# A change to a kernel

A Trainium2 kernel in Tile for eight cores. Each change is traced through the code before it is run; then its result is given, and at the end why.

## The inputs

From the reference program:

~~~python
kernel_name = 'mk_prb_d1_jaxref_r8_42e1d9'
~~~

The reference program's inputs, by name, type and shape, before any split over the cores:

~~~text
L0_attn_hidden_states: bfloat16 [1, 1024, 512]
L0_attn_in_proj_w: bfloat16 [18560, 512]
L0_attn_conv_w: bfloat16 [10240, 1, 4]
L0_attn_conv_b: bfloat16 [10240]
L0_attn_dt_bias: bfloat16 [128]
L0_attn_A_log: bfloat16 [128]
L0_attn_D: bfloat16 [128]
L0_attn_norm_w: bfloat16 [8192]
L0_attn_out_proj_w: bfloat16 [512, 8192]
L0_ffn_weight: bfloat16 [512, 512]
L0_ffn_bias: bfloat16 [512]
L0_ffn_weight_scale: bfloat16 [512, 16, 1]
L0_ffn_weight_zp: bfloat16 [512, 16, 1]
~~~

## The kernel

This version passes the check below.

~~~python
from contextlib import ExitStack
import numpy as np
import concourse.bass as bass
import concourse.tile as tile
from concourse import mybir
F32 = mybir.dt.float32
BF = mybir.dt.bfloat16
ALU = mybir.AluOpType
ACT = mybir.ActivationFunctionType
S, HID, NH, HD, CH = 1024, 512, 16, 64, 1024
NC = 8
PRE = "L0_attn_"
GROUPS = [list(range(8))]
C8 = ("core_a", "core_b", "hbm")
MAGIC = 12582912.0
def input_shard_spec():
    return {
        "L0_attn_dt_bias": (C8,),
        "L0_attn_A_log": (C8,),
        "L0_attn_D": (C8,),
        "L0_attn_norm_w": (C8,),
        "L0_attn_out_proj_w": (None, C8),
        "L0_ffn_weight": (None, C8),
        "L0_ffn_weight_scale": (None, C8, None),
        "L0_ffn_weight_zp": (None, C8, None),
    }
def _tables():
    p = np.arange(128)
    q = p % 32
    s, hp = q // 4, q % 4
    i = np.arange(128)
    f = np.zeros((128, 12 + 128 * 3 + 64), np.float32)
    f[:, 0] = (s == 0) | (s == 3)
    f[:, 1] = (s == 1) | (s == 4)
    f[:, 2] = (s == 2) | (s == 5)
    f[:, 3] = s == 0
    for k in range(4):
        step = (hp == k) * 1.0 - (hp == k - 1) * 1.0
        f[:, 4 + k] = step * (s < 3)
        f[:, 8 + k] = step * ((s >= 3) & (s < 6))
    f[:, 12:140] = p[:, None] == i
    f[:, 140:268] = p[:, None] <= i
    f[:, 268:396] = p[:, None] > i
    f[:, 396:460] = (p % 64)[:, None] == np.arange(64)
    return f
def kernel(tc, ins, outs):
    nc = tc.nc
    out = outs[0]
    x_d = ins[PRE + "hidden_states"][0]
    w_d = ins[PRE + "in_proj_w"]
    cw_d = ins[PRE + "conv_w"]
    cb_d = ins[PRE + "conv_b"]
    dtb_d = ins[PRE + "dt_bias"]
    al_d = ins[PRE + "A_log"]
    D_d = ins[PRE + "D"]
    nw_d = ins[PRE + "norm_w"]
    wo_d = ins[PRE + "out_proj_w"]
    fw_d = ins["L0_ffn_weight"]
    fb_d = ins["L0_ffn_bias"]
    fs_d = ins["L0_ffn_weight_scale"]
    fz_d = ins["L0_ffn_weight_zp"]
    pid = nc.partition_id()
    v, g, sc, te, sy = nc.vector, nc.gpsimd, nc.scalar, nc.tensor, nc.sync
    ET = mybir.EngineType
    ALL = {ET.PE, ET.Activation, ET.DVE, ET.Pool, ET.SP}
    tab_d = nc.inline_tensor(_tables(), "tab")
    ea_d = nc.dram_tensor("ea_scratch", [NC, NH, 128], BF)
    with ExitStack() as es:
        es.enter_context(tc.manual_schedule(engines=ALL))
        cp = es.enter_context(tc.sbuf_pool(name="const", bufs=1))
        pp = es.enter_context(tc.psum_pool(name="ps", bufs=4))
        ps1 = ExitStack()
        pe_ = ps1.enter_context(tc.psum_pool(name="pse", bufs=1))
        e1 = ExitStack()
        ep = e1.enter_context(tc.sbuf_pool(name="early", bufs=1))
        x_sb = ep.tile([128, NC, HID], BF, name="x_sb")
        WT = cp.tile([128, 4, 2320], BF, name="WT")
        WoT = cp.tile([128, 8, 512], BF, name="WoT")
        tab = ep.tile([128, 460], F32, name="tab_sb")
        dtb = ep.tile([128, 16], BF, name="dtb")
        alog = ep.tile([128, 16], BF, name="alog")
        Dbc = ep.tile([128, 16], BF, name="Dbc")
        cw = ep.tile([128, 10, 4], BF, name="cw")
        cb = ep.tile([128, 2], BF, name="cb")
        nw = ep.tile([128, 8], BF, name="nw")
        cbz = cp.tile([128, 512], BF, name="cbz")
        xr = ep.tile([128, NC, 64], BF, name="xr")
        fw = ep.tile([128, 4, 64], BF, name="fw")
        fs = ep.tile([128, 4, 2], BF, name="fs")
        fz = ep.tile([128, 4, 2], BF, name="fz")
        fb = ep.tile([65, 512], BF, name="fb")
        U = cp.tile([128, 10, S + 4], BF, name="U")
        adup = ep.tile([128, NC, 128], F32, name="adup")
        ldup = ep.tile([128, NC, 128], F32, name="ldup")
        nhalf = cp.tile([128, NC], F32, name="nhalf")
        cwf = cw_d[:, 0, :]
        for c in range(0, 8, 2):
            sy.dma_start(out=x_sb[:, c, :], in_=x_d[c * 128 : (c + 1) * 128, :])
            sc.dma_start(out=x_sb[:, c + 1, :], in_=x_d[(c + 1) * 128 : (c + 2) * 128, :])
        sc.dma_start(out=tab[:], in_=tab_d[:])
        sc.preload_act_table_set("natural_log_exp_and_others")
        sy.dma_start_transpose(out=WT[:, :, 0:16], in_=w_d[bass.ds(pid * 16 + 18432, 16), :])
        sy.dma_start_transpose(out=WT[:, :, 16:144], in_=w_d[bass.ds(pid * 128 + 16384, 128), :])
        sy.dma_start_transpose(out=WT[:, :, 144:272], in_=w_d[bass.ds(pid * 128 + 17408, 128), :])
        sy.dma_start(out=dtb[:], in_=dtb_d[:].partition_broadcast(128))
        sy.dma_start(out=alog[:], in_=al_d[:].partition_broadcast(128))
        for t in range(2):
            sy.dma_start_transpose(out=WT[:, :, 272 + 512 * t : 784 + 512 * t], in_=w_d[bass.ds(pid * 1024 + 8192 + 512 * t, 512), :])
        sy.dma_start(out=cw[:, 0:8, :], in_=cwf[bass.ds(pid * 1024, 1024), :].rearrange("(t p) k -> p t k", p=128))
        sy.dma_start(out=cw[:, 8, :], in_=cwf[bass.ds(pid * 128 + 8192, 128), :])
        sy.dma_start(out=cw[:, 9, :], in_=cwf[bass.ds(pid * 128 + 9216, 128), :])
        sy.dma_start(out=cb[:, 0:1], in_=cb_d[bass.ds(pid * 128 + 8192, 128)].rearrange("(p o) -> p o", o=1))
        sy.dma_start(out=cb[:, 1:2], in_=cb_d[bass.ds(pid * 128 + 9216, 128)].rearrange("(p o) -> p o", o=1))
        sy.dma_start(out=xr[:], in_=x_d[:, bass.ds(pid * 64, 64)].rearrange("(c p) k -> p c k", p=128))
        sy.dma_start(out=fw[:], in_=fw_d[:, :].rearrange("(t p) k -> p t k", p=128))
        sy.dma_start(out=fs[:], in_=fs_d[:, :, 0].rearrange("(t p) k -> p t k", p=128))
        sy.dma_start(out=fz[:], in_=fz_d[:, :, 0].rearrange("(t p) k -> p t k", p=128))
        sy.dma_start(out=fb[64:65, :], in_=fb_d[:].rearrange("(o n) -> o n", o=1))
        sy.dma_start(out=Dbc[:], in_=D_d[:].partition_broadcast(128))
        sy.dma_start(out=nw[:], in_=nw_d[:].rearrange("(t p) -> p t", p=128))
        g.memset(cbz[:], 0.0)
        g.memset(adup[:], 0.0)
        g.memset(ldup[:], 0.0)
        cbx = cb_d[bass.ds(pid * 1024, 1024)].rearrange("(t r k) -> r t k", r=2, k=64)
        for r in range(2):
            sy.dma_start(out=cbz[64 * r : 64 * r + 1, :].rearrange("p (t k) -> p t k", k=64), in_=cbx[r : r + 1])
        sy.dma_start_transpose(out=WT[:, :, 1296:2320], in_=w_d[bass.ds(pid * 1024, 1024), :])
        sy.dma_start_transpose(out=WoT[:], in_=wo_d[:, :])
        idf, trif, slow, id64 = tab[:, 12:140], tab[:, 140:268], tab[:, 268:396], tab[:, 396:460]
        idb = cp.tile([128, 128], BF, name="idb")
        id64b = ep.tile([128, 64], BF, name="id64b")
        selA = ep.tile([128, 4, 128], BF, name="selA")
        selB = ep.tile([128, 4, 128], BF, name="selB")
        maskneg = ep.tile([128, 128], BF, name="maskneg")
        ones_col = cp.tile([128, 1], BF, name="ones_col")
        ones_blk = cp.tile([128, 128], BF, name="ones_blk")
        onesf = ep.tile([128, 128], F32, name="onesf")
        v.memset(nhalf[:], -0.5)
        v.memset(onesf[:], 1.0)
        v.memset(ones_col[:], 1.0)
        v.memset(ones_blk[:], 1.0)
        xnT = cp.tile([128, 4, S], BF, name="xnT")
        mv = ep.tile([128, NC, 2], F32, name="mv")
        rs = ep.tile([128, NC], F32, name="rs")
        ve = ep.tile([128, NC], F32, name="ve")
        Aneg = ep.tile([128, 16], F32, name="Aneg")
        def stats(c):
            st = ep.tile([128, 6], F32, name="st", bufs=4)
            v.bn_stats(st[:], x_sb[:, c, :])
            v.bn_aggr(mv[:, c, :], st[:])
        def rstds(a, b):
            v.tensor_scalar(ve[:, a:b], mv[:, a:b, 1], 1e-5, None, ALU.add)
            g.tensor_tensor(rs[:, a:b], ve[:, a:b], nhalf[:, a:b], ALU.pow)
        def norm(c):
            xn = ep.tile([128, HID], BF, name="xn", bufs=3)
            v.tensor_scalar(xn[:], x_sb[:, c, :], mv[:, c, 0:1], rs[:, c : c + 1], ALU.subtract, ALU.mult)
            pt = pp.tile([128, 4, 128], BF, name="pt", tag="mm")
            for k in range(4):
                te.transpose(pt[:, k, :], xn[:, k * 128 : (k + 1) * 128], idb[:])
            sc.copy(xnT[:, :, c * 128 : (c + 1) * 128], pt[:])
        for c in range(3):
            stats(c)
        rstds(0, 3)
        for c in range(3, 6):
            stats(c)
        v.tensor_copy(idb[:], idf)
        for c in range(0, 2):
            norm(c)
        rstds(3, 6)
        norm(2)
        for c in range(6, 8):
            stats(c)
        rstds(6, 8)
        for c in range(3, 8):
            norm(c)
        sc.activation(Aneg[:], alog[:], ACT.Exp)
        g.tensor_copy(selA[:], tab[:, 4:8].unsqueeze(2).to_broadcast([128, 4, 128]))
        g.tensor_copy(selB[:], tab[:, 8:12].unsqueeze(2).to_broadcast([128, 4, 128]))
        g.memset(U[:, :, 0:4], 0.0)
        cols = [272 + 128 * t for t in range(8)] + [16, 144]
        def inproj(half, t, eng):
            pu = pp.tile([128, 512], F32, name="pu", tag="mm")
            for k in range(4):
                te.matmul(pu[:], WT[:, k, cols[t] : cols[t] + 128], xnT[:, k, half * 512 : half * 512 + 512], start=k == 0, stop=k == 3)
            o = U[:, t, 4 + half * 512 : 4 + half * 512 + 512]
            if eng == "a":
                sc.copy(o, pu[:])
            else:
                v.tensor_copy(o, pu[:])
        pdt = pp.tile([128, NC, 16], F32, name="pdt", tag="mm")
        for c in range(NC):
            for k in range(4):
                te.matmul(pdt[:, c, :], xnT[:, k, c * 128 : (c + 1) * 128], WT[:, k, 0:16], start=k == 0 and c == 0, stop=k == 3 and c == NC - 1)
        u = ep.tile([128, NC, 16], F32, name="u")
        dt = ep.tile([128, NC, 16], F32, name="dt")
        lnd = ep.tile([128, NC, 16], F32, name="lnd")
        a = ep.tile([128, NC, 16], F32, name="a")
        b16 = [128, NC, 16]
        adv = adup[:].rearrange("p c (r q) -> p c r q", r=4)
        ldv = ldup[:].rearrange("p c (r q) -> p c r q", r=4)
        av = a[:].rearrange("p c (r q) -> p c r q", r=4)
        lv = lnd[:].rearrange("p c (r q) -> p c r q", r=4)
        v.tensor_tensor(u[:], pdt[:], dtb[:].unsqueeze(1).to_broadcast(b16), ALU.add)
        v.scalar_tensor_tensor(dt[:], u[:], -1.0, u[:], ALU.mult, ALU.min)
        sc.activation(dt[:], dt[:], ACT.Exp)
        sc.activation(dt[:], dt[:], ACT.Ln, bias=1.0)
        inproj(0, 8, "a")
        v.scalar_tensor_tensor(dt[:], u[:], 0.0, dt[:], ALU.max, ALU.add)
        v.tensor_scalar(lnd[:], dt[:], 1e-19, None, ALU.max)
        v.scalar_tensor_tensor(a[:], dt[:], -1.0, Aneg[:].unsqueeze(1).to_broadcast(b16), ALU.mult, ALU.mult)
        sc.activation(lnd[:], lnd[:], ACT.Ln)
        for s in range(3):
            v.tensor_copy(adv[:, :, :, 4 * s : 4 * s + 4], av)
            g.tensor_copy(ldv[:, :, :, 4 * s + 12 : 4 * s + 16], lv)
        for s in range(3, 6):
            v.tensor_scalar(adv[:, :, :, 4 * s : 4 * s + 4], av, -1.0, None, ALU.mult)
        for t in [9, 0, 1, 2]:
            inproj(0, t, "a")
        hi = ep.tile([128, S], BF, name="hi")
        mid = ep.tile([128, S], BF, name="mid")
        R = ep.tile([128, S], BF, name="R")
        eA = ep.tile([128, S], BF, name="eA")
        v.tensor_scalar(maskneg[:], slow, -1e30, None, ALU.mult)
        def vrows(half):
            hs = slice(half * 512, half * 512 + 512)
            pv = pp.tile([128, 4, 128], F32, name="pv", tag="mm")
            for q in range(4):
                c = half * 4 + q
                te.matmul(pv[:, q, :], adup[:, c, :], trif, start=q == 0, stop=False)
                te.matmul(pv[:, q, :], ldup[:, c, :], idf, start=False, stop=q == 3)
            pvf = pv[:].rearrange("p a b -> p (a b)")
            r1 = ep.tile([128, 512], F32, name="r1", bufs=2)
            sc.activation(eA[:, hs], pvf, ACT.Exp, scale=tab[:, 3:4])
            v.tensor_copy(hi[:, hs], pvf)
            v.tensor_tensor(r1[:], pvf, hi[:, hs], ALU.subtract)
            v.tensor_copy(mid[:, hs], r1[:])
            v.tensor_tensor(r1[:], r1[:], mid[:, hs], ALU.subtract)
            v.tensor_scalar(r1[:], r1[:], tab[:, 2:3], None, ALU.mult)
            v.scalar_tensor_tensor(r1[:], mid[:, hs], tab[:, 1:2], r1[:], ALU.mult, ALU.add)
            v.scalar_tensor_tensor(R[:, hs], hi[:, hs], tab[:, 0:1], r1[:], ALU.mult, ALU.add)
        vrows(0)
        for t in [3, 4]:
            inproj(0, t, "a")
        vrows(1)
        for r in range(4):
            sy.dma_start(
                out=ea_d[:, 4 * r : 4 * r + 4, :].rearrange("c h i -> h c i"),
                in_=eA[32 * r : 32 * r + 4, :].rearrange("p (c i) -> p c i", c=NC),
            )
        for t in [5, 6]:
            inproj(0, t, "a")
        pw = pp.tile([128, 2, 128], F32, name="pw", tag="mm")
        af = a[:].rearrange("p c h -> p (c h)")
        wdec = ep.tile([128, NC, 16], F32, name="wdec")
        wd = cp.tile([128, NC, 16], BF, name="wd")
        decay = cp.tile([128, NC, 16], BF, name="decay")
        def chunkdecay():
            te.matmul(pw[:, 0, :], slow, af, start=True, stop=False)
            te.matmul(pw[:, 1, :], onesf[:], af, start=False, stop=True)
            v.tensor_tensor(wdec[:].rearrange("p c h -> p (c h)"), pw[:, 0, :], lnd[:].rearrange("p c h -> p (c h)"), ALU.add)
            sc.activation(wd[:], wdec[:], ACT.Exp)
            sc.activation(decay[:].rearrange("p c h -> p (c h)"), pw[:, 1, :], ACT.Exp)
        E = cp.tile([128, NC, 16, 128], BF, name="E")
        pEs = {}
        def estep(half, hp):
            if hp == 0:
                pEs[half] = pe_.tile([128, 4, 4, 128], F32, name="pE")
                for r in range(4):
                    te.matmul(pEs[half][:, r], idb[:], maskneg[:].unsqueeze(1).to_broadcast([128, 4, 128]), start=True, stop=False)
            pE = pEs[half]
            for r in range(4):
                rr = slice(32 * r, 32 * r + 32)
                te.matmul(pE[:, r].rearrange("p a b -> p (a b)"), selA[rr, hp, :], R[rr, half * 512 : half * 512 + 512], start=False, stop=False, skip_group_check=hp > 0)
            for q in range(4):
                c = half * 4 + q
                for r in range(4):
                    rr = slice(32 * r, 32 * r + 32)
                    te.matmul(pE[:, r, q, :], R[rr, c * 128 : c * 128 + 128], selB[rr, hp, :], start=False, stop=hp == 0 and q == 3, skip_group_check=hp > 0)
            sc.activation(E[:, half * 4 : half * 4 + 4, hp::4, :].rearrange("p q r i -> p r q i"), pE[:], ACT.Exp)
        cbf = cp.tile([128, 2], F32, name="cbf")
        nwf = ep.tile([128, 8], F32, name="nwf")
        diag = cp.tile([128, 8, 4, 64], BF, name="diag")
        diagB = cp.tile([128, 2, 4, 128], BF, name="diagB")
        DI = cp.tile([128, 16, 128], BF, name="DI")
        d1, d2 = [128, 8, 128], [128, 32, 64]
        rfs = ep.tile([128, 4, 2], F32, name="rfs")
        q32 = ep.tile([128, 4, 2, 32], F32, name="q32")
        dq = ep.tile([128, 4, 64], BF, name="dq")
        v.reciprocal(rfs[:], fs[:])
        b3 = [128, 8, 32]
        q3 = q32[:].rearrange("p t a b -> p (t a) b")
        fs3 = fs[:].rearrange("p t a -> p (t a)").unsqueeze(2).to_broadcast(b3)
        fz3 = fz[:].rearrange("p t a -> p (t a)").unsqueeze(2).to_broadcast(b3)
        rf3 = rfs[:].rearrange("p t a -> p (t a)").unsqueeze(2).to_broadcast(b3)
        xrT = ep.tile([65, S], BF, name="xrT")
        dqT = ep.tile([65, 512], BF, name="dqT")
        xrn = ep.tile([128, NC, 64], BF, name="xrn")
        b64 = [128, NC, 64]
        g.tensor_tensor(xrn[:], xr[:], mv[:, :, 0:1].to_broadcast(b64), ALU.subtract)
        g.tensor_tensor(xrn[:], xrn[:], rs[:].unsqueeze(2).to_broadcast(b64), ALU.mult)
        g.memset(xrT[64:65, :], 1.0)
        g.tensor_tensor(q3, fw[:].rearrange("p t (a b) -> p (t a) b", a=2), rf3, ALU.mult)
        g.tensor_tensor(q3, q3, fz3, ALU.add)
        g.tensor_scalar(q3, q3, MAGIC, None, ALU.add)
        g.tensor_scalar(q3, q3, -MAGIC, 0.0, ALU.add, ALU.max)
        g.tensor_scalar(q3, q3, 15.0, None, ALU.min)
        g.tensor_tensor(q3, q3, fz3, ALU.subtract)
        g.tensor_tensor(dq[:].rearrange("p t (a b) -> p (t a) b", a=2), q3, fs3, ALU.mult)
        g.tensor_copy(id64b[:], id64)
        g.tensor_tensor(
            DI[:], idb[:].unsqueeze(1).to_broadcast([128, 16, 128]), Dbc[:].unsqueeze(2).to_broadcast([128, 16, 128]), ALU.mult)
        pre = cp.tile([128, NC, 512], BF, name="pre")
        def ffn_t():
            pq = pp.tile([64, 4, 128], BF, name="pq", tag="mm")
            for t in range(4):
                te.transpose(pq[:, t, :], dq[:, t, :], idb[:])
            v.tensor_copy(dqT[0:64, :], pq[:].rearrange("p a b -> p (a b)"))
            v.tensor_scalar(dqT[64:65, :], fb[64:65, :], 0.125, None, ALU.mult)
            pr = pp.tile([64, NC, 128], BF, name="pr", tag="mm")
            for c in range(NC):
                te.transpose(pr[:, c, :], xrn[:, c, :], idb[:])
            v.tensor_copy(xrT[0:64, :], pr[:].rearrange("p a b -> p (a b)"))
        def ffn(c):
            pf = pp.tile([128, 512], F32, name="pf", tag="mm")
            te.matmul(pf[:], xrT[:, c * 128 : c * 128 + 128], dqT[:], start=True, stop=True)
            v.scalar_tensor_tensor(pre[:, c, :], x_sb[:, c, :], 0.125, pf[:], ALU.mult, ALU.add)
        estep(0, 0)
        chunkdecay()
        v.tensor_copy(cbf[:], cb[:])
        v.tensor_copy(nwf[:], nw[:])
        inproj(0, 7, "v")
        inproj(1, 8, "v")
        estep(0, 1)
        v.tensor_tensor(
            diagB[:].rearrange("p t k i -> p (t k) i"), idb[:].unsqueeze(1).to_broadcast(d1),
            cw[:, 8:10, :].rearrange("p t k -> p (t k)").unsqueeze(2).to_broadcast(d1), ALU.mult)
        inproj(1, 9, "v")
        inproj(1, 0, "v")
        estep(0, 2)
        inproj(1, 1, "v")
        inproj(1, 2, "v")
        estep(0, 3)
        v.tensor_tensor(
            diag[:].rearrange("p t k i -> p (t k) i"), id64b[:].unsqueeze(1).to_broadcast(d2),
            cw[:, 0:8, :].rearrange("p t k -> p (t k)").unsqueeze(2).to_broadcast(d2), ALU.mult)
        inproj(1, 3, "v")
        ffn_t()
        estep(1, 0)
        inproj(1, 4, "v")
        inproj(1, 5, "v")
        estep(1, 1)
        inproj(1, 6, "v")
        inproj(1, 7, "v")
        estep(1, 2)
        for c in range(8):
            ffn(c)
        for t in range(8):
            v.tensor_scalar(WoT[:, t, :], WoT[:, t, :], nwf[:, t : t + 1], None, ALU.mult)
        estep(1, 3)
        e1.close()
        ps1.close()
        py = es.enter_context(tc.psum_pool(name="psy", bufs=2, reuse_waits="tile"))
        sp = es.enter_context(tc.sbuf_pool(name="scan", bufs=2, reuse_waits="tile"))
        BT = cp.tile([128, S], BF, name="BT")
        CT = cp.tile([128, S], BF, name="CT")
        Bk = cp.tile([128, NC, 128], BF, name="Bk")
        sz = cp.tile([128, 8, S], BF, name="sz")
        Xs, Ms, Mos, ebs, xsds, ygs, sqs, yps, ms_ = {}, {}, {}, {}, {}, {}, {}, {}, {}
        St = {0: None}
        groups = [(0, 1, 2, 3), (4, 5, 6), (7,)]
        def loadeb(c):
            if 0 < c < NC:
                ebs[c] = sp.tile([128, 16, 128], BF, name="eb")
                sy.dma_start(out=ebs[c][:], in_=ea_d[c].partition_broadcast(128))
        def convbc(q):
            qs = slice(q * 256, q * 256 + 256)
            for tb, dst in ((0, BT), (1, CT)):
                pc = pp.tile([128, 256], F32, name="pc", tag="mm")
                for k in range(4):
                    te.matmul(pc[:], diagB[:, tb, k, :], U[:, 8 + tb, q * 256 + k + 1 : q * 256 + k + 257], start=k == 0, stop=k == 3)
                sc.activation(dst[:, qs], pc[:], ACT.Silu, bias=cbf[:, tb : tb + 1])
        def bk(q):
            pb = pp.tile([128, 2, 128], BF, name="pb", tag="mm")
            for e in range(2):
                te.transpose(pb[:, e, :], BT[:, q * 256 + e * 128 : q * 256 + e * 128 + 128], idb[:])
            v.tensor_copy(Bk[:, 2 * q : 2 * q + 2, :], pb[:])
        def convx(c):
            pc = py.tile([128, 2, 8, 64], F32, name="pcx", tag="cv", bufs=1)
            for r in range(2):
                rr = slice(64 * r, 64 * r + 64)
                te.matmul(pc[:, r].rearrange("p a b -> p (a b)"), ones_blk[rr, :], cbz[rr, :], start=True, stop=False)
            for t in range(8):
                for k in range(4):
                    for r in range(2):
                        rr = slice(64 * r, 64 * r + 64)
                        te.matmul(pc[:, r, t, :], U[rr, t, c * 128 + k + 1 : c * 128 + k + 129], diag[rr, t, k, :], start=False, stop=k == 3 and t == 7)
            X = sp.tile([128, 8, 2, 64], BF, name="X", bufs=3)
            sc.activation(X[:].rearrange("p t r k -> p r t k"), pc[:], ACT.Silu)
            Xs[c] = X[:].rearrange("p t r k -> p (t r) k")
        def gate(q, t2):
            qs = slice(q * 256, q * 256 + 256)
            pz = pp.tile([128, 2, 256], F32, name="pz", tag="mm")
            for e in range(2):
                t = 2 * t2 + e
                for k in range(4):
                    te.matmul(pz[:, e, :], WT[:, k, 1296 + t * 128 : 1424 + t * 128], xnT[:, k, qs], start=k == 0 and e == 0, stop=k == 3 and e == 1)
            sc.activation(sz[:, 2 * t2 : 2 * t2 + 2, qs], pz[:], ACT.Silu)
        def xdecay(c):
            if c < NC - 1:
                xsds[c] = sp.tile([128, 16, 64], BF, name="xsd")
                g.tensor_tensor(xsds[c][:], Xs[c], wd[:, c].unsqueeze(2).to_broadcast([128, 16, 64]), ALU.mult)
        def mix(c):
            cs = slice(c * 128, c * 128 + 128)
            pg = pp.tile([128, 128], F32, name="pg", tag="mm")
            te.matmul(pg[:], BT[:, cs], CT[:, cs], start=True, stop=True)
            Gm = sp.tile([128, 128], BF, name="Gm")
            v.tensor_copy(Gm[:], pg[:])
            Ms[c] = sp.tile([128, 16, 128], BF, name="M")
            v.tensor_tensor(Ms[c][:], E[:, c], Gm[:].unsqueeze(1).to_broadcast([128, 16, 128]), ALU.mult)
        def mixo(c):
            Mos[c] = sp.tile([128, 16, 128], BF, name="Mo")
            v.tensor_tensor(Mos[c][:], ebs[c][:], CT[:, c * 128 : c * 128 + 128].unsqueeze(1).to_broadcast([128, 16, 128]), ALU.mult)
        def ymm(c):
            cs = slice(c * 128, c * 128 + 128)
            X, yg = Xs[c], sp.tile([128, 8, 128], BF, name="yg")
            ygs[c] = yg
            nm = 3 if c > 0 else 2
            for b in range(2):
                ps = py.tile([128, 4, 128], F32, name="psy", tag="y")
                for q in range(4):
                    for m in range(nm):
                        for e in range(2):
                            h = b * 8 + q * 2 + e
                            o = ps[64 * e : 64 * e + 64, q, :]
                            lhs = St[c][:, h, :] if m == 2 else X[:, h, :]
                            rhs = (Ms[c], DI, None)[m][:, h, :] if m < 2 else Mos[c][:, h, :]
                            te.matmul(o, lhs, rhs, start=q == 0 and m == 0, stop=q == 3 and m == nm - 1)
                v.tensor_tensor(yg[:, 4 * b : 4 * b + 4, :], ps[:], sz[:, 4 * b : 4 * b + 4, cs], ALU.mult)
            sqs[c] = sp.tile([128, 8, 128], BF, name="sq")
            sc.activation(sqs[c][:], yg[:], ACT.Square)
        def sdecay(c):
            if 0 < c < NC - 1:
                Sd = sp.tile([128, 16, 64], BF, name="Sd")
                g.tensor_tensor(Sd[:], St[c][:], decay[:, c].unsqueeze(2).to_broadcast([128, 16, 64]), ALU.mult)
                return Sd
        def state(c, Sd):
            if c == NC - 1:
                return
            Sn = sp.tile([128, 16, 64], BF, name="Sn")
            for b in range(2):
                pst = pp.tile([128, 8, 64], F32, name="pst", tag="mm")
                te.matmul(pst[:].rearrange("p a b -> p (a b)"), Bk[:, c, :], xsds[c][:, 8 * b : 8 * b + 8, :].rearrange("p a b -> p (a b)"), start=True, stop=True)
                if c > 0:
                    v.tensor_tensor(Sn[:, 8 * b : 8 * b + 8, :], pst[:], Sd[:, 8 * b : 8 * b + 8, :], ALU.add)
                else:
                    v.tensor_copy(Sn[:, 8 * b : 8 * b + 8, :], pst[:])
            St[c + 1] = Sn
        def norms(c):
            pss = pp.tile([128, 1], F32, name="pss", tag="mm")
            for t in range(8):
                te.matmul(pss[:], sqs[c][:, t, :], ones_col[:], start=t == 0, stop=t == 7)
            rstd = sp.tile([128, 1], F32, name="rstd")
            v.tensor_scalar(rstd[:], pss[:], 1.0 / 1024, 1e-5, ALU.mult, ALU.add)
            g.tensor_tensor(rstd[:], rstd[:], nhalf[:, 0:1], ALU.pow)
            ms_[c] = rstd
        def proj(c):
            po = pp.tile([128, 512], F32, name="po", tag="mm")
            for t in range(8):
                te.matmul(po[:], ygs[c][:, t, :], WoT[:, t, :], start=t == 0, stop=t == 7)
            return po
        def proj_out(c, po):
            gi = [i for i in range(3) if c in groups[i]][0]
            if c == groups[gi][0]:
                yps[gi] = sp.tile([128, len(groups[gi]), 512], BF, name="yp%d" % gi, bufs=1)
            v.scalar_tensor_tensor(yps[gi][:, c - groups[gi][0], :], po[:], ms_[c][:], pre[:, c, :], ALU.mult, ALU.add)
        def exchange(gi):
            yp, n, c0 = yps[gi], len(groups[gi]), groups[gi][0]
            red = sp.tile([128, 64 * n], BF, name="red%d" % gi, bufs=1)
            fin = sp.tile([128, 8, 64 * n], BF, name="fin%d" % gi, bufs=1)
            with tc.collective(replica_groups=GROUPS, sems=2, shared_outs=[red[:], fin[:]], shared_ins=[yp[:]]) as cc:
                inc = cc.remote_dma_broadcast_einops(
                    red[:], yp[:].rearrange("p c (s k) -> p (c s) k", k=64).rearrange("p (s c) k -> p s (c k)", s=8), remote_sem=cc.sems[0], reduce="R p S f -> S p f", op=ALU.add)
                cc.wait_inc(cc.sems[0], inc, acquire=[red[:]], acquire_for_writing=[yp[:]])
                inc = cc.remote_dma_broadcast_einops(
                    fin[:], red[:], remote_sem=cc.sems[1], repeat="R p f -> S p R f")
                cc.wait_inc(cc.sems[1], inc, acquire=[fin[:]])
            fv = fin[:].rearrange("p r f -> p (r f)").rearrange("p (c k) -> p c k", c=n)
            for i in range(n):
                c = c0 + i
                sy.dma_start(out=out[0, c * 128 : c * 128 + 128, :], in_=fv[:, i, :])
        loadeb(1)
        loadeb(2)
        convbc(0)
        convx(0)
        xdecay(0)
        for t2 in range(2):
            gate(0, t2)
        mix(0)
        bk(0)
        convx(1)
        for t2 in range(2, 4):
            gate(0, t2)
        for c in range(NC):
            q, e = c // 2 + 1, c % 2
            if c > 0:
                norms(c - 1)
            Sd = sdecay(c)
            if c + 1 < NC:
                xdecay(c + 1)
                mix(c + 1)
            ymm(c)
            state(c, Sd)
            if c > 0:
                po = proj(c - 1)
            if c + 1 < NC:
                mixo(c + 1)
                loadeb(c + 3)
            if c > 0:
                proj_out(c - 1, po)
            if q < 4:
                if e == 0:
                    convbc(q)
                convx(c + 2)
                for t2 in range(2 * e, 2 * e + 2):
                    gate(q, t2)
                if e == 0:
                    bk(q)
            for gi in range(2):
                if c - 1 == groups[gi][-1]:
                    exchange(gi)
        norms(NC - 1)
        proj_out(NC - 1, proj(NC - 1))
        exchange(2)
~~~

## The check

Each version is built for the chip and then run in the instruction-level simulator with its race detector on. The run must end, and the outputs must be finite and agree with the reference within bounds. A version can fail by a data race, a semaphore race, a deadlock, NaN or inf, wrong values, a read of memory that it has not written, or a refusal by the build. The simulator fills memory that was never written with NaN and refuses most reads of bytes that still belong to an earlier tile. Tile gives a tile its slot at its first write; tiles of one tag take their slots in the order in which the code first writes them, while other ready work may be reordered; a deadlock over slots is found when the kernel is built.

## Change 1, to the kernel above

~~~diff
--- before.py
+++ after.py
@@ -1,5 +1,6 @@
 from contextlib import ExitStack
 import numpy as np
+import ml_dtypes
 import concourse.bass as bass
 import concourse.tile as tile
 from concourse import mybir
@@ -29,10 +30,9 @@
     q = p % 32
     s, hp = q // 4, q % 4
     i = np.arange(128)
-    f = np.zeros((128, 12 + 128 * 3 + 64), np.float32)
-    f[:, 0] = (s == 0) | (s == 3)
-    f[:, 1] = (s == 1) | (s == 4)
-    f[:, 2] = (s == 2) | (s == 5)
+    f = np.zeros((128, 12 + 128 * 3 + 32), np.float32)
+    f[:, 0] = -1.0 * ((s != 0) & (s != 3))
+    f[:, 2] = -1.0 * ((s == 2) | (s == 5))
     f[:, 3] = s == 0
     for k in range(4):
         step = (hp == k) * 1.0 - (hp == k - 1) * 1.0
@@ -41,7 +41,7 @@
     f[:, 12:140] = p[:, None] == i
     f[:, 140:268] = p[:, None] <= i
     f[:, 268:396] = p[:, None] > i
-    f[:, 396:460] = (p % 64)[:, None] == np.arange(64)
+    f[:, 396:428] = (p % 32)[:, None] == np.arange(32)
     return f
 def kernel(tc, ins, outs):
     nc = tc.nc
@@ -64,6 +64,7 @@
     ET = mybir.EngineType
     ALL = {ET.PE, ET.Activation, ET.DVE, ET.Pool, ET.SP}
     tab_d = nc.inline_tensor(_tables(), "tab")
+    eye_d = nc.inline_tensor(np.eye(128).astype(ml_dtypes.bfloat16), "eye")
     ea_d = nc.dram_tensor("ea_scratch", [NC, NH, 128], BF)
     with ExitStack() as es:
         es.enter_context(tc.manual_schedule(engines=ALL))
@@ -76,7 +77,7 @@
         x_sb = ep.tile([128, NC, HID], BF, name="x_sb")
         WT = cp.tile([128, 4, 2320], BF, name="WT")
         WoT = cp.tile([128, 8, 512], BF, name="WoT")
-        tab = ep.tile([128, 460], F32, name="tab_sb")
+        tab = ep.tile([128, 428], F32, name="tab_sb")
         dtb = ep.tile([128, 16], BF, name="dtb")
         alog = ep.tile([128, 16], BF, name="alog")
         Dbc = ep.tile([128, 16], BF, name="Dbc")
@@ -94,16 +95,19 @@
         ldup = ep.tile([128, NC, 128], F32, name="ldup")
         nhalf = cp.tile([128, NC], F32, name="nhalf")
         cwf = cw_d[:, 0, :]
-        for c in range(0, 8, 2):
+        idb = cp.tile([128, 128], BF, name="idb")
+        sc.dma_start(out=idb[:], in_=eye_d[:])
+        for c in range(2):
             sy.dma_start(out=x_sb[:, c, :], in_=x_d[c * 128 : (c + 1) * 128, :])
-            sc.dma_start(out=x_sb[:, c + 1, :], in_=x_d[(c + 1) * 128 : (c + 2) * 128, :])
-        sc.dma_start(out=tab[:], in_=tab_d[:])
+        for c in range(2, 8, 2):
+            sy.dma_start(out=x_sb[:, c : c + 2, :], in_=x_d[c * 128 : (c + 2) * 128, :].rearrange("(c p) k -> p c k", p=128))
         sc.preload_act_table_set("natural_log_exp_and_others")
-        sy.dma_start_transpose(out=WT[:, :, 0:16], in_=w_d[bass.ds(pid * 16 + 18432, 16), :])
         sy.dma_start_transpose(out=WT[:, :, 16:144], in_=w_d[bass.ds(pid * 128 + 16384, 128), :])
         sy.dma_start_transpose(out=WT[:, :, 144:272], in_=w_d[bass.ds(pid * 128 + 17408, 128), :])
-        sy.dma_start(out=dtb[:], in_=dtb_d[:].partition_broadcast(128))
-        sy.dma_start(out=alog[:], in_=al_d[:].partition_broadcast(128))
+        sy.dma_start_transpose(out=WT[:, :, 0:16], in_=w_d[bass.ds(pid * 16 + 18432, 16), :])
+        sy.dma_start(out=tab[:], in_=tab_d[:])
+        sc.dma_start(out=dtb[:], in_=dtb_d[:].partition_broadcast(128))
+        sc.dma_start(out=alog[:], in_=al_d[:].partition_broadcast(128))
         for t in range(2):
             sy.dma_start_transpose(out=WT[:, :, 272 + 512 * t : 784 + 512 * t], in_=w_d[bass.ds(pid * 1024 + 8192 + 512 * t, 512), :])
         sy.dma_start(out=cw[:, 0:8, :], in_=cwf[bass.ds(pid * 1024, 1024), :].rearrange("(t p) k -> p t k", p=128))
@@ -121,14 +125,13 @@
         g.memset(cbz[:], 0.0)
         g.memset(adup[:], 0.0)
         g.memset(ldup[:], 0.0)
-        cbx = cb_d[bass.ds(pid * 1024, 1024)].rearrange("(t r k) -> r t k", r=2, k=64)
-        for r in range(2):
-            sy.dma_start(out=cbz[64 * r : 64 * r + 1, :].rearrange("p (t k) -> p t k", k=64), in_=cbx[r : r + 1])
+        cbx = cb_d[bass.ds(pid * 1024, 1024)].rearrange("(t b r k) -> b r t k", b=2, r=2, k=32)
+        for r, a in ((0, 0), (0, 1), (1, 0), (1, 1)):
+            sy.dma_start(out=cbz[64 * r : 64 * r + 1, :].rearrange("p (a t k) -> p a t k", a=2, k=32)[:, a], in_=cbx[r : r + 1, a])
         sy.dma_start_transpose(out=WT[:, :, 1296:2320], in_=w_d[bass.ds(pid * 1024, 1024), :])
         sy.dma_start_transpose(out=WoT[:], in_=wo_d[:, :])
-        idf, trif, slow, id64 = tab[:, 12:140], tab[:, 140:268], tab[:, 268:396], tab[:, 396:460]
-        idb = cp.tile([128, 128], BF, name="idb")
-        id64b = ep.tile([128, 64], BF, name="id64b")
+        idf, trif, slow, id32 = tab[:, 12:140], tab[:, 140:268], tab[:, 268:396], tab[:, 396:428]
+        id32b = ep.tile([128, 32], BF, name="id32b")
         selA = ep.tile([128, 4, 128], BF, name="selA")
         selB = ep.tile([128, 4, 128], BF, name="selB")
         maskneg = ep.tile([128, 128], BF, name="maskneg")
@@ -144,6 +147,16 @@
         rs = ep.tile([128, NC], F32, name="rs")
         ve = ep.tile([128, NC], F32, name="ve")
         Aneg = ep.tile([128, 16], F32, name="Aneg")
+        cols = [272 + 128 * t for t in range(8)] + [16, 144]
+        def inproj(half, t, eng):
+            pu = pp.tile([128, 512], F32, name="pu", tag="mm")
+            for k in range(4):
+                te.matmul(pu[:], WT[:, k, cols[t] : cols[t] + 128], xnT[:, k, half * 512 : half * 512 + 512], start=k == 0, stop=k == 3)
+            o = U[:, t, 4 + half * 512 : 4 + half * 512 + 512]
+            if eng == "a":
+                sc.copy(o, pu[:])
+            else:
+                v.tensor_copy(o, pu[:])
         def stats(c):
             st = ep.tile([128, 6], F32, name="st", bufs=4)
             v.bn_stats(st[:], x_sb[:, c, :])
@@ -158,39 +171,40 @@
             for k in range(4):
                 te.transpose(pt[:, k, :], xn[:, k * 128 : (k + 1) * 128], idb[:])
             sc.copy(xnT[:, :, c * 128 : (c + 1) * 128], pt[:])
-        for c in range(3):
-            stats(c)
-        rstds(0, 3)
-        for c in range(3, 6):
-            stats(c)
-        v.tensor_copy(idb[:], idf)
-        for c in range(0, 2):
-            norm(c)
-        rstds(3, 6)
+        wps = pp.tile([128, 128], F32, name="wps", tag="mm")
+        for i in range(28):
+            te.matmul(wps[:], ones_blk[:], ones_blk[:], start=True, stop=True)
+        stats(0)
+        stats(1)
+        rstds(0, 2)
+        stats(2)
+        norm(0)
+        norm(1)
+        stats(3)
+        rstds(2, 4)
+        stats(4)
         norm(2)
-        for c in range(6, 8):
-            stats(c)
+        norm(3)
+        stats(5)
+        rstds(4, 6)
+        inproj(0, 8, "a")
+        stats(6)
+        norm(4)
+        norm(5)
+        stats(7)
         rstds(6, 8)
-        for c in range(3, 8):
-            norm(c)
+        inproj(0, 9, "a")
+        norm(6)
+        norm(7)
         sc.activation(Aneg[:], alog[:], ACT.Exp)
         g.tensor_copy(selA[:], tab[:, 4:8].unsqueeze(2).to_broadcast([128, 4, 128]))
         g.tensor_copy(selB[:], tab[:, 8:12].unsqueeze(2).to_broadcast([128, 4, 128]))
         g.memset(U[:, :, 0:4], 0.0)
-        cols = [272 + 128 * t for t in range(8)] + [16, 144]
-        def inproj(half, t, eng):
-            pu = pp.tile([128, 512], F32, name="pu", tag="mm")
-            for k in range(4):
-                te.matmul(pu[:], WT[:, k, cols[t] : cols[t] + 128], xnT[:, k, half * 512 : half * 512 + 512], start=k == 0, stop=k == 3)
-            o = U[:, t, 4 + half * 512 : 4 + half * 512 + 512]
-            if eng == "a":
-                sc.copy(o, pu[:])
-            else:
-                v.tensor_copy(o, pu[:])
         pdt = pp.tile([128, NC, 16], F32, name="pdt", tag="mm")
         for c in range(NC):
             for k in range(4):
                 te.matmul(pdt[:, c, :], xnT[:, k, c * 128 : (c + 1) * 128], WT[:, k, 0:16], start=k == 0 and c == 0, stop=k == 3 and c == NC - 1)
+        rfs = ep.tile([128, 4, 2], F32, name="rfs")
         u = ep.tile([128, NC, 16], F32, name="u")
         dt = ep.tile([128, NC, 16], F32, name="dt")
         lnd = ep.tile([128, NC, 16], F32, name="lnd")
@@ -204,7 +218,7 @@
         v.scalar_tensor_tensor(dt[:], u[:], -1.0, u[:], ALU.mult, ALU.min)
         sc.activation(dt[:], dt[:], ACT.Exp)
         sc.activation(dt[:], dt[:], ACT.Ln, bias=1.0)
-        inproj(0, 8, "a")
+        inproj(0, 0, "a")
         v.scalar_tensor_tensor(dt[:], u[:], 0.0, dt[:], ALU.max, ALU.add)
         v.tensor_scalar(lnd[:], dt[:], 1e-19, None, ALU.max)
         v.scalar_tensor_tensor(a[:], dt[:], -1.0, Aneg[:].unsqueeze(1).to_broadcast(b16), ALU.mult, ALU.mult)
@@ -214,8 +228,8 @@
             g.tensor_copy(ldv[:, :, :, 4 * s + 12 : 4 * s + 16], lv)
         for s in range(3, 6):
             v.tensor_scalar(adv[:, :, :, 4 * s : 4 * s + 4], av, -1.0, None, ALU.mult)
-        for t in [9, 0, 1, 2]:
-            inproj(0, t, "a")
+        inproj(0, 1, "a")
+        v.reciprocal(rfs[:], fs[:])
         hi = ep.tile([128, S], BF, name="hi")
         mid = ep.tile([128, S], BF, name="mid")
         R = ep.tile([128, S], BF, name="R")
@@ -230,24 +244,20 @@
                 te.matmul(pv[:, q, :], ldup[:, c, :], idf, start=False, stop=q == 3)
             pvf = pv[:].rearrange("p a b -> p (a b)")
             r1 = ep.tile([128, 512], F32, name="r1", bufs=2)
+            v.tensor_copy(hi[:, hs], pvf)
+            v.scalar_tensor_tensor(r1[:], hi[:, hs], tab[:, 0:1], pvf, ALU.mult, ALU.add)
+            v.tensor_copy(mid[:, hs], r1[:])
+            v.scalar_tensor_tensor(R[:, hs], mid[:, hs], tab[:, 2:3], r1[:], ALU.mult, ALU.add)
             sc.activation(eA[:, hs], pvf, ACT.Exp, scale=tab[:, 3:4])
-            v.tensor_copy(hi[:, hs], pvf)
-            v.tensor_tensor(r1[:], pvf, hi[:, hs], ALU.subtract)
-            v.tensor_copy(mid[:, hs], r1[:])
-            v.tensor_tensor(r1[:], r1[:], mid[:, hs], ALU.subtract)
-            v.tensor_scalar(r1[:], r1[:], tab[:, 2:3], None, ALU.mult)
-            v.scalar_tensor_tensor(r1[:], mid[:, hs], tab[:, 1:2], r1[:], ALU.mult, ALU.add)
-            v.scalar_tensor_tensor(R[:, hs], hi[:, hs], tab[:, 0:1], r1[:], ALU.mult, ALU.add)
         vrows(0)
-        for t in [3, 4]:
-            inproj(0, t, "a")
+        inproj(0, 2, "a")
         vrows(1)
         for r in range(4):
             sy.dma_start(
                 out=ea_d[:, 4 * r : 4 * r + 4, :].rearrange("c h i -> h c i"),
                 in_=eA[32 * r : 32 * r + 4, :].rearrange("p (c i) -> p c i", c=NC),
             )
-        for t in [5, 6]:
+        for t in [3, 4]:
             inproj(0, t, "a")
         pw = pp.tile([128, 2, 128], F32, name="pw", tag="mm")
         af = a[:].rearrange("p c h -> p (c h)")
@@ -279,14 +289,12 @@
             sc.activation(E[:, half * 4 : half * 4 + 4, hp::4, :].rearrange("p q r i -> p r q i"), pE[:], ACT.Exp)
         cbf = cp.tile([128, 2], F32, name="cbf")
         nwf = ep.tile([128, 8], F32, name="nwf")
-        diag = cp.tile([128, 8, 4, 64], BF, name="diag")
+        diag = cp.tile([128, 8, 4, 32], BF, name="diag")
         diagB = cp.tile([128, 2, 4, 128], BF, name="diagB")
         DI = cp.tile([128, 16, 128], BF, name="DI")
-        d1, d2 = [128, 8, 128], [128, 32, 64]
-        rfs = ep.tile([128, 4, 2], F32, name="rfs")
+        d1, d2 = [128, 8, 128], [128, 32, 32]
         q32 = ep.tile([128, 4, 2, 32], F32, name="q32")
         dq = ep.tile([128, 4, 64], BF, name="dq")
-        v.reciprocal(rfs[:], fs[:])
         b3 = [128, 8, 32]
         q3 = q32[:].rearrange("p t a b -> p (t a) b")
         fs3 = fs[:].rearrange("p t a -> p (t a)").unsqueeze(2).to_broadcast(b3)
@@ -306,7 +314,7 @@
         g.tensor_scalar(q3, q3, 15.0, None, ALU.min)
         g.tensor_tensor(q3, q3, fz3, ALU.subtract)
         g.tensor_tensor(dq[:].rearrange("p t (a b) -> p (t a) b", a=2), q3, fs3, ALU.mult)
-        g.tensor_copy(id64b[:], id64)
+        g.tensor_copy(id32b[:], id32)
         g.tensor_tensor(
             DI[:], idb[:].unsqueeze(1).to_broadcast([128, 16, 128]), Dbc[:].unsqueeze(2).to_broadcast([128, 16, 128]), ALU.mult)
         pre = cp.tile([128, NC, 512], BF, name="pre")
@@ -328,35 +336,43 @@
         chunkdecay()
         v.tensor_copy(cbf[:], cb[:])
         v.tensor_copy(nwf[:], nw[:])
-        inproj(0, 7, "v")
-        inproj(1, 8, "v")
+        inproj(0, 5, "v")
+        inproj(0, 6, "v")
         estep(0, 1)
         v.tensor_tensor(
             diagB[:].rearrange("p t k i -> p (t k) i"), idb[:].unsqueeze(1).to_broadcast(d1),
             cw[:, 8:10, :].rearrange("p t k -> p (t k)").unsqueeze(2).to_broadcast(d1), ALU.mult)
+        inproj(0, 7, "v")
+        inproj(1, 8, "v")
+        estep(0, 2)
         inproj(1, 9, "v")
         inproj(1, 0, "v")
-        estep(0, 2)
+        estep(0, 3)
+        v.tensor_tensor(
+            diag[:].rearrange("p t k i -> p (t k) i"), id32b[:].unsqueeze(1).to_broadcast(d2),
+            cw[:, 0:8, :].rearrange("p t k -> p (t k)").unsqueeze(2).to_broadcast(d2), ALU.mult)
         inproj(1, 1, "v")
         inproj(1, 2, "v")
-        estep(0, 3)
-        v.tensor_tensor(
-            diag[:].rearrange("p t k i -> p (t k) i"), id64b[:].unsqueeze(1).to_broadcast(d2),
-            cw[:, 0:8, :].rearrange("p t k -> p (t k)").unsqueeze(2).to_broadcast(d2), ALU.mult)
+        estep(1, 0)
         inproj(1, 3, "v")
         ffn_t()
-        estep(1, 0)
+        ffn(0)
+        estep(1, 1)
         inproj(1, 4, "v")
+        ffn(1)
+        ffn(2)
+        ffn(3)
+        estep(1, 2)
         inproj(1, 5, "v")
-        estep(1, 1)
+        ffn(4)
+        ffn(5)
         inproj(1, 6, "v")
+        estep(1, 3)
+        ffn(6)
+        ffn(7)
         inproj(1, 7, "v")
-        estep(1, 2)
-        for c in range(8):
-            ffn(c)
         for t in range(8):
             v.tensor_scalar(WoT[:, t, :], WoT[:, t, :], nwf[:, t : t + 1], None, ALU.mult)
-        estep(1, 3)
         e1.close()
         ps1.close()
         py = es.enter_context(tc.psum_pool(name="psy", bufs=2, reuse_waits="tile"))
@@ -385,18 +401,18 @@
                 te.transpose(pb[:, e, :], BT[:, q * 256 + e * 128 : q * 256 + e * 128 + 128], idb[:])
             v.tensor_copy(Bk[:, 2 * q : 2 * q + 2, :], pb[:])
         def convx(c):
-            pc = py.tile([128, 2, 8, 64], F32, name="pcx", tag="cv", bufs=1)
+            pc = py.tile([128, 4, 8, 32], F32, name="pcx", tag="cv", bufs=1)
             for r in range(2):
                 rr = slice(64 * r, 64 * r + 64)
-                te.matmul(pc[:, r].rearrange("p a b -> p (a b)"), ones_blk[rr, :], cbz[rr, :], start=True, stop=False)
+                te.matmul(pc[:, 2 * r : 2 * r + 2].rearrange("p z a b -> p (z a b)"), ones_blk[rr, :], cbz[rr, :], start=True, stop=False)
             for t in range(8):
                 for k in range(4):
-                    for r in range(2):
-                        rr = slice(64 * r, 64 * r + 64)
-                        te.matmul(pc[:, r, t, :], U[rr, t, c * 128 + k + 1 : c * 128 + k + 129], diag[rr, t, k, :], start=False, stop=k == 3 and t == 7)
-            X = sp.tile([128, 8, 2, 64], BF, name="X", bufs=3)
+                    for r in range(4):
+                        rr = slice(32 * r, 32 * r + 32)
+                        te.matmul(pc[:, r, t, :], U[rr, t, c * 128 + k + 1 : c * 128 + k + 129], diag[rr, t, k, :], start=False, stop=k == 3 and t == 7 and r % 2 == 1)
+            X = sp.tile([128, 8, 4, 32], BF, name="X", bufs=3)
             sc.activation(X[:].rearrange("p t r k -> p r t k"), pc[:], ACT.Silu)
-            Xs[c] = X[:].rearrange("p t r k -> p (t r) k")
+            Xs[c] = X[:].rearrange("p t r k -> p (t r k)").rearrange("p (h k) -> p h k", k=64)
         def gate(q, t2):
             qs = slice(q * 256, q * 256 + 256)
             pz = pp.tile([128, 2, 256], F32, name="pz", tag="mm")
@@ -417,6 +433,8 @@
             v.tensor_copy(Gm[:], pg[:])
             Ms[c] = sp.tile([128, 16, 128], BF, name="M")
             v.tensor_tensor(Ms[c][:], E[:, c], Gm[:].unsqueeze(1).to_broadcast([128, 16, 128]), ALU.mult)
+        def mixd(c):
+            v.tensor_tensor(Ms[c][:], Ms[c][:], DI[:], ALU.add)
         def mixo(c):
             Mos[c] = sp.tile([128, 16, 128], BF, name="Mo")
             v.tensor_tensor(Mos[c][:], ebs[c][:], CT[:, c * 128 : c * 128 + 128].unsqueeze(1).to_broadcast([128, 16, 128]), ALU.mult)
@@ -424,7 +442,7 @@
             cs = slice(c * 128, c * 128 + 128)
             X, yg = Xs[c], sp.tile([128, 8, 128], BF, name="yg")
             ygs[c] = yg
-            nm = 3 if c > 0 else 2
+            nm = 2 if c > 0 else 1
             for b in range(2):
                 ps = py.tile([128, 4, 128], F32, name="psy", tag="y")
                 for q in range(4):
@@ -432,8 +450,8 @@
                         for e in range(2):
                             h = b * 8 + q * 2 + e
                             o = ps[64 * e : 64 * e + 64, q, :]
-                            lhs = St[c][:, h, :] if m == 2 else X[:, h, :]
-                            rhs = (Ms[c], DI, None)[m][:, h, :] if m < 2 else Mos[c][:, h, :]
+                            lhs = St[c][:, h, :] if m else X[:, h, :]
+                            rhs = Mos[c][:, h, :] if m else Ms[c][:, h, :]
                             te.matmul(o, lhs, rhs, start=q == 0 and m == 0, stop=q == 3 and m == nm - 1)
                 v.tensor_tensor(yg[:, 4 * b : 4 * b + 4, :], ps[:], sz[:, 4 * b : 4 * b + 4, cs], ALU.mult)
             sqs[c] = sp.tile([128, 8, 128], BF, name="sq")
@@ -473,21 +491,26 @@
             if c == groups[gi][0]:
                 yps[gi] = sp.tile([128, len(groups[gi]), 512], BF, name="yp%d" % gi, bufs=1)
             v.scalar_tensor_tensor(yps[gi][:, c - groups[gi][0], :], po[:], ms_[c][:], pre[:, c, :], ALU.mult, ALU.add)
-        def exchange(gi):
-            yp, n, c0 = yps[gi], len(groups[gi]), groups[gi][0]
+        exs = {}
+        def fold(gi):
+            yp, n = yps[gi], len(groups[gi])
             red = sp.tile([128, 64 * n], BF, name="red%d" % gi, bufs=1)
             fin = sp.tile([128, 8, 64 * n], BF, name="fin%d" % gi, bufs=1)
-            with tc.collective(replica_groups=GROUPS, sems=2, shared_outs=[red[:], fin[:]], shared_ins=[yp[:]]) as cc:
-                inc = cc.remote_dma_broadcast_einops(
-                    red[:], yp[:].rearrange("p c (s k) -> p (c s) k", k=64).rearrange("p (s c) k -> p s (c k)", s=8), remote_sem=cc.sems[0], reduce="R p S f -> S p f", op=ALU.add)
-                cc.wait_inc(cc.sems[0], inc, acquire=[red[:]], acquire_for_writing=[yp[:]])
-                inc = cc.remote_dma_broadcast_einops(
-                    fin[:], red[:], remote_sem=cc.sems[1], repeat="R p f -> S p R f")
-                cc.wait_inc(cc.sems[1], inc, acquire=[fin[:]])
+            ctx = tc.collective(replica_groups=GROUPS, sems=2, shared_outs=[red[:], fin[:]], shared_ins=[yp[:]])
+            cc = ctx.__enter__()
+            inc = cc.remote_dma_broadcast_einops(
+                red[:], yp[:].rearrange("p c (s k) -> p (c s) k", k=64).rearrange("p (s c) k -> p s (c k)", s=8), remote_sem=cc.sems[0], reduce="R p S f -> S p f", op=ALU.add)
+            exs[gi] = (ctx, cc, inc, red, fin)
+        def gather(gi):
+            yp, n, c0 = yps[gi], len(groups[gi]), groups[gi][0]
+            ctx, cc, inc, red, fin = exs[gi]
+            cc.wait_inc(cc.sems[0], inc, acquire=[red[:]], acquire_for_writing=[yp[:]])
+            inc = cc.remote_dma_broadcast_einops(
+                fin[:], red[:], remote_sem=cc.sems[1], repeat="R p f -> S p R f")
+            cc.wait_inc(cc.sems[1], inc, acquire=[fin[:]])
+            ctx.__exit__(None, None, None)
             fv = fin[:].rearrange("p r f -> p (r f)").rearrange("p (c k) -> p c k", c=n)
-            for i in range(n):
-                c = c0 + i
-                sy.dma_start(out=out[0, c * 128 : c * 128 + 128, :], in_=fv[:, i, :])
+            sy.dma_start(out=out[0, c0 * 128 : (c0 + n) * 128, :].rearrange("(c p) k -> p c k", p=128), in_=fv)
         loadeb(1)
         loadeb(2)
         convbc(0)
@@ -496,6 +519,7 @@
         for t2 in range(2):
             gate(0, t2)
         mix(0)
+        mixd(0)
         bk(0)
         convx(1)
         for t2 in range(2, 4):
@@ -513,6 +537,7 @@
             if c > 0:
                 po = proj(c - 1)
             if c + 1 < NC:
+                mixd(c + 1)
                 mixo(c + 1)
                 loadeb(c + 3)
             if c > 0:
@@ -525,9 +550,15 @@
                     gate(q, t2)
                 if e == 0:
                     bk(q)
-            for gi in range(2):
-                if c - 1 == groups[gi][-1]:
-                    exchange(gi)
+            if c == 4:
+                fold(0)
+            if c == 5:
+                gather(0)
+            if c == 7:
+                fold(1)
+        po = proj(NC - 1)
         norms(NC - 1)
-        proj_out(NC - 1, proj(NC - 1))
-        exchange(2)
+        proj_out(NC - 1, po)
+        gather(1)
+        fold(2)
+        gather(2)
~~~

### Trace

1. The diff, in order.
   - Tables: `ml_dtypes` import. `tab` shrinks from 460 to 428 columns; column 0 holds -1 for s not in {0,3}, column 2 holds -1 for s in {2,5}, and a 32-wide eye replaces the 64-wide one.
   - Loads: `idb` comes by DMA from `eye_d`; `x_sb` loads are regrouped; `tab`, `dtb`, `alog` and the `WT` transposes are reordered; `cbz` is filled by four DMAs.
   - Front part: `inproj` is defined earlier; 28 warm-up matmuls go to `wps` (tag "mm"); stats, norm and `inproj` are reordered; `rfs` moves up; `vrows` is shorter.
   - Middle: `diag` is 32 wide; the `inproj`/`ffn`/`estep` order changes.
   - `convx`: PSUM tile `[128, 4, 8, 32]`, four row blocks.
   - Scan: `mixd` adds `DI` into `Ms`; `ymm` drops the `DI` matmul; `exchange` splits into `fold` and `gather`; one output DMA per group.

2. Tables. Width 12+384+32 = 428 matches the tile, and `tab[:, 396:428]` is its last slice. Column 1 is no longer read. For s=0, `tab[:, 0:1]` is 0, so r1 = pv, and with column 2 at 0, R = bf16(pv), the old hi. For s=1, r1 = pv-hi and R = bf16(r1), the old mid. For s=2, R = r1-mid. For s=6,7 `adup` and `ldup` are zero, so R is 0. The values agree. The new scalar_tensor_tensor takes one PSUM tensor (`pvf`) and one SBUF tensor, within the one-PSUM-input rule.

3. Loads. Chunks 0 and 1 come singly, and c=2,4,6 load pairs 2-3, 4-5, 6-7 through `(c p) k -> p c k`; all eight are covered. `idb` is written before the first transpose reads it, and Tile tracks the DMA. `tab` is first read by `selA`, after its DMA. All transposing DMAs remain on the `sy` queue.

4. Warm-up. `ones_blk` is memset in the vector block above the matmuls. Each of the 28 has start=True into one bank, and nobody reads `wps`; its slot is one of four "mm" slots and is released after its last write. No unwritten byte is consumed.

5. Early `inproj`. Does `inproj(0, 8, "a")` read an unwritten `xnT`? It reads columns 0..511, so chunks 0..3, and `norm(3)` stands before it. `rstds(2, 4)` follows `stats(3)`. Half 0 sees t = 8,9,0,1,2,3,4,5,6,7 and half 1 sees 8,9,0..7; each strip is written once. `ffn(0)` follows `ffn_t()`, and `ffn(7)` precedes `e1.close()`. Closed.

6. Bias rows. `cbx[b, r, t, k]` is channel 128t+64b+32r+k. The DMA (r, a) puts `cbx[r, a]` at row 64r, offset 256a+32t+k. The bias matmul spreads row 64r over `pc[:, 2r:2r+2]`, flat z*256+t*32+k, meaning channel 128t+32(2r+z)+k. These agree for r=1, a=1, t=7: 896+96+k.

7. `convx` values. Block r reads U partitions 32r..32r+31 and a 32×32 diagonal, giving channel 128t+32r+k. X is `[128, t, r, k]`, so flattening gives 128t+32r+k and 64-wide heads as before. The first write per bank is start=True over all 512 columns, so later start=False matmuls accumulate. The flags hold.

8. `convx` banks. The tile has 4×8×32×4 = 4096 bytes per partition: two banks. Block r takes 1024 bytes, so r=0,1 lie in bank 0 and r=2,3 in bank 1. For t=0, k=0 the PE issues:
   - r=0: rows 0-31, bank 0, bytes 0..127;
   - r=1: rows 32-63, bank 0, bytes 1024..1151;
   - r=2: rows 64-95, bank 1;
   - r=3: rows 96-127, bank 1.
   Each output spans 128 partitions, so r=0 and r=1 touch every quadrant of bank 0. Does something order them? The Trainium skill's PSUM page says different row tiles cannot access the same PSUM bank at once, that software must synchronise them, and that such writes measured as collision error 1004 at 4 or more fp32 columns; here there are 32. The tensor engine page describes matmuls on distinct row groups as running concurrently, starting about 4 ns apart. Completion in program order does not prevent that overlap. Tile leaves two PE instructions in queue order only, and explicitly excepts row tiles sharing a bank; nothing in `convx` waits.

9. Comparison with the old shape. Before, `pc[:, r]` for r=0,1 was one bank per 64-row tile. `estep` likewise gives each 32-row block its own bank in `pE[:, r]`. Only the new `convx` puts two row tiles in one bank. It repeats for t=0..7, k=0..3: at the middle t=4, k=2, r=2 and r=3 write bank 1 at 512 bytes into their own 1024-byte blocks; the last t=7, k=3 pair does the same. The first trip is `convx(0)`, ahead of the loop.

10. `mixd`. `Ms[c]` is written by `mix(c)` then added to `DI`, whose writer is gpsimd far earlier. `mixd(0)` precedes the loop and `mixd(c+1)` precedes `ymm(c+1)`. X·(M+DI) equals the two old matmuls, save one bf16 rounding on the diagonal. `nm` is 1 for c=0, so m=1 never touches `St[0]`.

11. Exchange. At c=4, `proj_out(3)` has run, so `fold(0)` reads a full `yp0`; at c=7 group (4,5,6) is full. `gather(0)` at c=5 precedes `fold(1)`, so contexts do not nest; `gather(1)` precedes `fold(2)`. The order is the same on all cores, so no wait cycle shows. How the builder treats ordinary work between enter and exit is not printed. `fv` is `[128, n, 512]`, matching the output DMA. The last `po` takes one of four "mm" slots while `pss` takes another.

12. Forecast. Values, first writers and slots hold. The fault found is the unsynchronised pair of row tiles in one PSUM bank in `convx(0)`, present on every schedule since the issue order is fixed in the code. The likely failure is a PSUM bank conflict; the remaining doubt is whether the simulator's detector counts two PE writes.

Verdict before the run: it fails with a data race (chance of passing: 30 in 100).

### Result

The version failed with a data race.

~~~text
concourse.bass_interp.WorkerRaceCondition: Worker process crashed during simulation: 1 (exit code 1), 2 (exit code 1), 3 (exit code 1), 4 (exit code 1), 5 (exit code 1), 6 (exit code 1), 7 (exit code 1), 8 (exit code 1)
Worker 1 raised bass_rust.PsumBankConflict: PSUM bank conflict (core 0): PE WRITE(pcx_824) and the earlier PE WRITE(pcx_824) both use PSUM bank 4, partitions 0-31, and nothing orders them: the earlier instruction is PE instruction #760 and engine PE is only synchronized with PE instructions through #728. PSUM collision: two Tensor Engine matmuls from different row tiles (stationary operands at SBUF partitions 0 and 32, tiling mode 32x128) write the same PSUM bank quadrant (partitions 0-127 and 0-127) without ordering. The PE array runs different row tiles of one tiling mode concurrently; on tr [cut]
Prior Instruction I-827 :  PE Matmult out=[dt.float32@pcx_824_set:[[1024, 128], [1, 32]]] in=[dt.bfloat16@diag_461_set:[[1024, 32], [1, 32]], dt.bfloat16@U_131_set+1:[[10280, 32], [1, 128]]] start_tensor_calc=False stop_tensor_calc=False tile_size=(32, 128) tile_position=(0, 0) ldweights=False  layer=timed_kernel
Current Instruction I-828 :  PE Matmult out=[dt.float32@pcx_824_set+256:[[1024, 128], [1, 32]]] in=[dt.bfloat16@diag_461_set+32768:[[1024, 32], [1, 32]], dt.bfloat16@U_131_set+328961:[[10280, 32], [1, 128]]] start_tensor_calc=False stop_tensor_calc=False tile_size=(32, 128) tile_position=(32, 0) ldweights=False  layer=timed_kernel
Prior Instruction Traceback:
File "kernel.py", line 517, in kernel
convx(0)
File "kernel.py", line 412, in convx
te.matmul(pc[:, r, t, :], U[rr, t, c * 128 + k + 1 : c * 128 + k + 129], diag[rr, t, k, :], start=False, stop=k == 3 and t == 7 and r % 2 == 1)
~~~

## Trying a fix

Step 8 found this fault: the message names bank 4 of `pcx`, PE WRITE against PE WRITE, stationary operands at partitions 0 and 32. Its text is cut after "on tr". Four banks would exceed PSUM, so row tiles need separate banks in pairs, with ScalarE's read between pairs.

~~~diff
--- before.py
+++ after.py
@@ -128,5 +128,5 @@
         cbx = cb_d[bass.ds(pid * 1024, 1024)].rearrange("(t b r k) -> b r t k", b=2, r=2, k=32)
         for r, a in ((0, 0), (0, 1), (1, 0), (1, 1)):
-            sy.dma_start(out=cbz[64 * r : 64 * r + 1, :].rearrange("p (a t k) -> p a t k", a=2, k=32)[:, a], in_=cbx[r : r + 1, a])
+            sy.dma_start(out=cbz[64 * r + 32 * a : 64 * r + 32 * a + 1, 0:256].rearrange("p (t k) -> p t k", k=32), in_=cbx[r : r + 1, a])
         sy.dma_start_transpose(out=WT[:, :, 1296:2320], in_=w_d[bass.ds(pid * 1024, 1024), :])
         sy.dma_start_transpose(out=WoT[:], in_=wo_d[:, :])
@@ -402,15 +402,16 @@
             v.tensor_copy(Bk[:, 2 * q : 2 * q + 2, :], pb[:])
         def convx(c):
-            pc = py.tile([128, 4, 8, 32], F32, name="pcx", tag="cv", bufs=1)
-            for r in range(2):
-                rr = slice(64 * r, 64 * r + 64)
-                te.matmul(pc[:, 2 * r : 2 * r + 2].rearrange("p z a b -> p (z a b)"), ones_blk[rr, :], cbz[rr, :], start=True, stop=False)
-            for t in range(8):
-                for k in range(4):
-                    for r in range(4):
-                        rr = slice(32 * r, 32 * r + 32)
-                        te.matmul(pc[:, r, t, :], U[rr, t, c * 128 + k + 1 : c * 128 + k + 129], diag[rr, t, k, :], start=False, stop=k == 3 and t == 7 and r % 2 == 1)
             X = sp.tile([128, 8, 4, 32], BF, name="X", bufs=3)
-            sc.activation(X[:].rearrange("p t r k -> p r t k"), pc[:], ACT.Silu)
+            for h in range(2):
+                pc = py.tile([128, 2, 16, 32], F32, name="pcx", tag="cv", bufs=1)
+                for z in range(2):
+                    rr = slice(64 * h + 32 * z, 64 * h + 32 * z + 32)
+                    te.matmul(pc[:, z, 0:8, :].rearrange("p a b -> p (a b)"), ones_blk[rr, :], cbz[rr, 0:256], start=True, stop=False)
+                for t in range(8):
+                    for k in range(4):
+                        for z in range(2):
+                            rr = slice(64 * h + 32 * z, 64 * h + 32 * z + 32)
+                            te.matmul(pc[:, z, t, :], U[rr, t, c * 128 + k + 1 : c * 128 + k + 129], diag[rr, t, k, :], start=False, stop=k == 3 and t == 7)
+                sc.activation(X[:, :, 2 * h : 2 * h + 2, :].rearrange("p t r k -> p r t k"), pc[:, :, 0:8, :], ACT.Silu)
             Xs[c] = X[:].rearrange("p t r k -> p (t r k)").rearrange("p (h k) -> p h k", k=64)
         def gate(q, t2):
~~~

Within a pair each row tile owns one bank, bias matmul included; the next pair takes the single slot only after the activation that waited for the earlier matmuls. The tile still fills two banks, so the total stays eight. Bias rows now sit at partitions 0, 32, 64 and 96, matching the blocks. The unread half of each bank is harmless. The main remaining risk is a fault in the split `fold` and `gather` collectives that the early stop hid. Chance of passing: 82 in 100.

The patched version passed the check.

The run confirms that one row tile per bank, with ScalarE's read between the pairs, passes; the patched version was not run on a chip. The patch cures the fault and keeps the 32-wide `diag`. It gives up the overlap of all four row blocks: the second pair waits for the first pair's activation, one more per chunk. The moved bias rows in `cbz` were not tested alone, but the code shows their need: each bias matmul now reads one 32-row block and columns 0:256 of `cbz`, so with the old layout the blocks at partitions 32 and 96 would read zeros and get no bias.

## Why change 1 failed

The rule comes from the Trainium skill's PSUM page: different row tiles may not write one bank quadrant at once, and queue order on the PE does not separate them. In the passing kernel `r` ran over two 64-row blocks and `pc[:, r]` was a whole 2 KiB bank. In change 1 `r` runs over four 32-row blocks and `pc[:, r]` is 1 KiB, so two row tiles share each bank over all 128 partitions with nothing waiting between their matmuls.

On a chip, the page reports error 1004 measured for such writes at four or more fp32 columns.

The trace in hindsight. The forecast was right. Step 8 decided it, and step 9 named what protected the old shape. The result settles the doubt in step 12: the detector does count two PE writes. Step 11 left open how the builder treats ordinary work between `fold` and `gather`; the patched version keeps those lines and passes, so that doubt closes for the check. It likewise keeps `mixd`, the shorter `vrows`, the early `inproj` calls and the warm-up matmuls, which agrees with steps 2, 4, 5 and 10.

To carry over. When a change splits a matmul into more row tiles, recount the PSUM bytes per block and check that two different row tiles of one tiling mode never write the same bank quadrant without a wait or an explicit drain between them.
